# A change to a kernel

A Trainium2 kernel in raw Bass. Each change is traced through the code before it is run; then its result is given, and at the end why.

## The inputs

From the reference program:

~~~python
kernel_name = 'mk_perceiver_d2_seqx_r2_0c2e60'
~~~

The reference program's inputs, by name, type and shape:

~~~text
x: float32 [4, 128, 512]
ctx_1024: float32 [4, 2048, 512]
L0_xattn_Wq: float32 [512, 512]
L0_xattn_bq: float32 [512]
L0_xattn_Wk: float32 [512, 512]
L0_xattn_bk: float32 [512]
L0_xattn_Wv: float32 [512, 512]
L0_xattn_bv: float32 [512]
L0_xattn_Wo: float32 [512, 512]
L0_xattn_bo: float32 [512]
L0_attn_W_in: float32 [2320, 512]
L0_attn_conv_w: float32 [1280, 4]
L0_attn_conv_b: float32 [1280]
L0_attn_dt_bias: float32 [16]
L0_attn_A_log: float32 [16]
L0_attn_D_param: float32 [16]
L0_attn_norm_w: float32 [1024]
L0_attn_W_out: float32 [512, 1024]
L0_ffn_gate_w: float32 [8, 512]
L0_ffn_gate_b: float32 [8]
L0_ffn_expert_bias: float32 [8]
L0_ffn_w1: float32 [8, 512, 2048]
L0_ffn_b1: float32 [8, 2048]
L0_ffn_w2: float32 [8, 2048, 512]
L0_ffn_b2: float32 [8, 512]
L1_xattn_w_q: float32 [512, 512]
L1_xattn_b_q: float32 [512]
L1_xattn_w_kv: float32 [512, 1024]
L1_xattn_b_kv: float32 [1024]
L1_xattn_w_out: float32 [512, 512]
L1_xattn_b_out: float32 [512]
L1_attn_Wq: float32 [512, 512]
L1_attn_bq: float32 [512]
L1_attn_Wk: float32 [512, 512]
L1_attn_bk: float32 [512]
L1_attn_Wv: float32 [512, 512]
L1_attn_bv: float32 [512]
L1_attn_Wo: float32 [512, 512]
L1_attn_bo: float32 [512]
L1_ffn_gate_w: float32 [8, 512]
L1_ffn_w_gate: float32 [8, 256, 512]
L1_ffn_w_up: float32 [8, 256, 512]
L1_ffn_w_down: float32 [8, 512, 256]
~~~

## The kernel

This version passes the check below. Parts that the changes do not touch are left out, as marked.

~~~python
from contextlib import ExitStack
import math
import concourse.bass as bass
from concourse import mybir
F32 = mybir.dt.float32
ALU = mybir.AluOpType
ACT = mybir.ActivationFunctionType
AX = mybir.AxisListType
P = 128
B = 4
T = B * P
D = 512
KD = D // P
# ... lines 14 to 17 left out
H = 16
DK = D // H
G = H // 4
DI = 1024
NS = 128
HD = 64
CB = (DI + 2 * NS) // P
TAPS = 4
# ... lines 26 to 31 stand in the diff
EPS = 1e-5
# ... lines 33 to 39 stand in the diff
NCOL = _n
ROW = {}
_n = 0
for _name, _w in (("bo0", D), ("bv1", D), ("bo1", D), ("bv2", D), ("bo2", D),
# ... lines 44 to 48 left out
class Tiles:
    def __init__(self, sems, plan, banks=8):
        self.ready, self.read = sems[0], {"act": sems[1], "dve": sems[2]}
        self.banks = banks
        self.number, self.reader, self.count = {}, {}, {}
# ... lines 54 to 60 left out
    def bank(self, key):
        return self.number[key] % self.banks
    def wait_free(self, pe, key):
        n = self.number[key] - self.banks
        if n >= 0:
            old = self.keys[n]
            pe.wait_ge(self.read[self.reader[old]], self.count[old])
    def wait_ready(self, eng, key):
        eng.wait_ge(self.ready, self.number[key] + 1)
    def wait_read(self, eng, key):
        eng.wait_ge(self.read[self.reader[key]], self.count[key])
    def signal(self, key):
        return self.read[self.reader[key]]
def build(nc, a, out):
    ctx = ExitStack()
    with ctx:
        def sb(name, shape):
            return ctx.enter_context(nc.sbuf_tensor(name, shape, F32))
        def sem(name):
            return ctx.enter_context(nc.semaphore(name))
        F32R = mybir.dt.float32r
        def overlay(name, at, shape, dt=F32):
            size = 4 * math.prod(shape[1:])
            assert at + size <= OVERLAY, name
            return nc.alloc_sbuf_tensor_at(name, shape, dt, offset=overlay_at + at)
        X = sb("X", [P, B, D])
        xn = sb("xn", [P, B, D])
        cols = sb("cols", [P, NCOL])
        bv0 = sb("bv0", [P, D])
        heads_of = sb("heads_of", [P, 4])
        ident = sb("ident", [P, P])
        ones8 = sb("ones8", [E, P])
        ramp8 = sb("ramp8", [P, E])
# ... lines 94 to 98 left out
        onehot = sb("onehot", [P, B, E])
# ... lines 100 to 106 left out
        KB = 1024
# ... lines 108 to 126 left out
        arena = overlay("arena", 0, [P, ARENA])
        xnT = overlay("xnT", 136 * KB, [P, KD, T])
        rows = overlay("rows", 144 * KB, [P, NROW])
        choiceT = overlay("choiceT", 165 * KB, [E, T])
        choiceE = overlay("choiceE", 167 * KB, [E, 2, T])
        dts = overlay("dts", 171 * KB, [P, 10, B * H])
# ... lines 133 to 138 stand in the diff
            v = arena[0:dt_p, at * 512:at * 512 + n]
            if len(shape) == 2:
                v = v.rearrange("p (a b) -> p a b", a=shape[0])
            if len(shape) == 3:
                v = v.rearrange("p (a b c) -> p a b c", a=shape[0], b=shape[1])
            return v
# ... lines 145 to 156 left out
        GT = part(35, B, P)
        gated = part(48, B, DI)
        gT = part(38, DI // P, T)
# ... lines 160 to 188 stand in the diff
        def row(name):
            return rows[:, ROW[name][0]:ROW[name][1]]
        consts_made = sem("consts_made")
# ... lines 192 to 200 left out
        s2 = [sem("s2_ready"), sem("s2_act"), sem("s2_dve")]
# ... lines 202 to 207 left out
        masks_made = sem("masks_made")
# ... lines 209 to 238 left out
        gated_ready = sem("gated_ready")
        sq_ready = sem("sq_ready")
        dtx_ready = sem("dtx_ready")
        w1_loaded = [sem(f"w1_loaded{n}") for n in range(NW)]
# ... lines 243 to 256 stand in the diff
        sm_probs = sem("sm_probs")
        csum_ready = sem("csum_ready")
        attn_ready = [sem("attn_readyA"), sem("attn_readyB"), sem("attn_readyC")]
# ... lines 260 to 262 left out
        choiceT_ready = sem("choiceT_ready")
        choice_row = sem("choice_row")
        spread = sem("spread")
# ... lines 266 to 271 stand in the diff
        sp_waited = sem("sp_waited")
        def turn_plan(st):
            return [((st, "turn", b), "act") for b in range(B)]
        plan1 = turn_plan("n0") + [(("q0", m), "dve") for m in range(G)]
        tiles1 = Tiles(s1, plan1)
        plan2 = turn_plan("a0") + [(("o0", b), "dve") for b in range(B)] + turn_plan("n1")
# ... lines 278 to 281 left out
        plan2 += [(("gt", b), "dve") for b in range(B)]
        SEG = [(b, q) for b in range(B) for q in range(4)]
        for n, (b, q) in enumerate(SEG):
            plan2 += [(("seg", b, q), "act")]
            if n % 4 == 3:
                plan2 += [(("y", b, 0), "dve"), (("y", b, 1), "dve")]
# ... lines 288 to 294 stand in the diff
            p += [(("k" + st, m), "act") for m in range(G)] + [(("v" + st, b), "dve") for b in range(B)]
            if st == "3":
                p += [("row0", "act")]
# ... lines 298 to 307 left out
        tiles3 = Tiles(s3, plan3)
# ... lines 309 to 320 left out
        def _(sp):
            def wait_in_loop(semaphore, value):
                sp.wait_ge(semaphore, value)
                sp.sem_inc(sp_waited, 1)
            sp.dma_start(X[:], a["x"].rearrange("b p d -> p b d")).then_inc(x_loaded, 16)
            sp.dma_start(cols[:], a["cols"]).then_inc(consts_loaded, 16)
            sp.dma_start(bv0[:], a["bv0"]).then_inc(consts_loaded, 16)
            sp.dma_start(wq0[:], a["wq0"]).then_inc(w0_loaded, 16)
            sp.dma_start(w_raw[:], a["w_kv0"]).then_inc(w_loaded, 16)
            for j in range(NZB):
                sp.dma_start(ctx_raw[:, j], a["ctxT"][0, j]).then_inc(ctx_loaded[j], 16)
            with sp.Fori(0, B - 1) as b:
                for j in range(NZB):
                    wait_in_loop(kv_tile, b * 2 * H + (PROLOGUE + tiles_before(8 + j) + 1))
                    sp.dma_start(ctx_raw[:, j], a["ctxT"][bass.ds(b + 1, 1), j].rearrange("o p k z -> (o p) k z"))\
                      .then_inc(ctx_loaded[j], 16)
            sp.wait_ge(kv_tile, PROLOGUE + 2 * H * B - 12)
            sp.dma_start(wo0, a["wo0"]).then_inc(wo0_loaded, 16)
            for dst, src in ((w_xbc, "w_xbc"), (w_zdt, "w_zdt"), (w_out, "w_out")):
# ... lines 340 to 370 stand in the diff
        def _(pool):
            def near_diagonal(m, start, keep, fill, pattern, channel, made, count):
                pool.memset(m, start).then_inc(made, 1)
                pool.wait_ge(made, count)
                pool.affine_select(out=m, in_=m, compare_op=keep, fill=fill, base=0, pattern=pattern,
                                   channel_multiplier=channel).then_inc(made, 1)
# ... lines 377 to 391 left out
            def split_queries(n, q):
                mask = heads_of[:].unsqueeze(2).to_broadcast([P, 4, P])
                pool.sem_inc(pool_step, 1)
                pool.tensor_tensor(q_hi[:], q, mask, ALU.mult).then_inc(q_hi_made, 1)
                pool.wait_ge(q_hi_made, n + 1)
                pool.sem_inc(pool_step, 1)
                pool.tensor_tensor(q_lo[:], q, q_hi[:].bitcast(F32), ALU.subtract).then_inc(q_rest_made, 1)
                pool.wait_ge(q_rest_made, n + 1)
                pool.tensor_tensor(q_lo[:], q_lo[:].bitcast(F32), mask, ALU.mult).then_inc(q_ready, 1)
# ... lines 401 to 420 left out
            with pool.Fori(0, B - 1) as b:
                batch_splits(b, False)
            batch_splits(B - 1, True)
            pool.wait_ge(o_written, B * G + 2)
# ... lines 425 to 430 stand in the diff
        @block.scalar
        def _(act):
            steps = [0]
            def step(ins):
                steps[0] += 1
                ins.then_inc(act_step, 1)
                act.wait_ge(act_step, steps[0])
# ... lines 438 to 441 left out
            def turn_read(tiles, st, dst):
                for b in range(B):
                    tiles.wait_ready(act, (st, "turn", b))
                    act.activation(dst[:, :, b * P:(b + 1) * P],
                                   ps[:, tiles.bank((st, "turn", b))].rearrange("p (k t) -> p k t", k=KD),
                                   ACT.Copy).then_inc(tiles.read["act"], 1)
            rstd_start(0)
            act.wait_ge(w_loaded, 16)
            for n in range(2):
                act.activation(w_hi[:, n], w_raw[:, n], ACT.Copy).then_inc(w_hi_made, 1)
# ... lines 452 to 457 left out
            def exps(s, i):
                act.wait_ge(max_ready, s + 1)
                act.wait_ge(turned, 4 * s + 4)
                for c in range(2):
                    act.activation(probs[:, c * 1024:(c + 1) * 1024],
                                   ps[:, 2 * c:2 * c + 2].rearrange("p a z -> p (a z)"), ACT.Exp,
                                   bias=negmax[:, i % 2, 0:1], accum_out=rsum[:, (i // 4) % 2, i % 4, c:c + 1])\
# ... lines 465 to 512 left out
            for n, (b, f) in enumerate([(b, f) for b in range(B) for f in range(2)]):
# ... lines 514 to 516 left out
                act.activation(sig[:, n % 4], ps[:, tiles2.bank(("z", b, f))], ACT.Sigmoid).then_inc(z_sig, 1)
# ... lines 518 to 524 left out
            for b in range(B):
                for f in range(2):
                    tiles2.wait_ready(act, ("xt", b, f))
                    act.activation(xtok[:, b, f * 512:(f + 1) * 512], ps[:, tiles2.bank(("xt", b, f))],
                                   ACT.Copy).then_inc(tiles2.read["act"], 1)
            for n, (b, q) in enumerate(SEG):
# ... lines 531 to 533 left out
                act.activation(decay[:, n % 4], ps[:, tiles2.bank(("seg", b, q))], ACT.Exp)\
                   .then_inc(tiles2.read["act"], 1)
            for b in range(B):
                act.wait_ge(gated_ready, b + 1)
                step(act.activation(sqj, gated[:, b], ACT.Square, accum_out=small[:, 4, b:b + 1]))
            act.sem_inc(sq_ready, 1)
# ... lines 540 to 542 left out
            for b in range(B):
                for f in range(2):
                    tiles2.wait_ready(act, ("gturn", b, f))
                    act.activation(gT[:, 4 * f:4 * f + 4, b * P:(b + 1) * P],
                                   ps[:, tiles2.bank(("gturn", b, f))].rearrange("p (k t) -> p k t", k=4),
                                   ACT.Copy).then_inc(tiles2.read["act"], 1)
            rstd_start(2)
# ... lines 550 to 563 stand in the diff
                for m in range(G):
                    tiles3.wait_ready(act, ("k" + st, m))
                    act.activation(kT[:, m], ps[:, tiles3.bank(("k" + st, m))], ACT.Identity,
                                   bias=col(kbias, m)).then_inc(tiles3.read["act"], 1)
                if st == "3":
# ... lines 569 to 572 left out
                    ins.then_inc(tiles3.read["act"], 1)
                for b in range(B):
                    for g in range(G):
                        n = b * G + g
                        base = 0 if st == "3" else B * G
                        act.wait_ge(sm_scaled, base + n + 1)
                        if n >= 1 or st == "4":
                            act.wait_ge(sm_probs, base + n)
                        act.activation(pr[:, n % 4], sc[:, n % 4], ACT.Exp).then_inc(sm_exp, 1)
# ... lines 582 to 584 left out
                        act.activation(prT[:, n % 4], ps[:, tiles3.bank(("t" + st, b, g))], ACT.Copy)\
                           .then_inc(tiles3.read["act"], 1)
# ... lines 587 to 608 left out
        def _(dve):
            steps = [0]
            def step(ins):
                steps[0] += 1
                ins.then_inc(dve_step, 1)
                dve.wait_ge(dve_step, steps[0])
# ... lines 615 to 668 left out
            def context_sum(batch, n):
                j, k = n // 2, slice(n % 2 * 2, n % 2 * 2 + 2)
                dve.wait_ge(ctx_loaded[j], batch * 16 + 16)
                dst = csum_blk[:, j, k] if isinstance(batch, int) else \
# ... lines 673 to 686 left out
            def group_output(n, g, batch):
                def own(ins, k):
# ... lines 689 to 694 left out
                dst = xn[:, batch, g * P:(g + 1) * P] if isinstance(batch, int) else \
                    xn[:, bass.ds(batch, 1), g * P:(g + 1) * P].rearrange("p o t -> p (o t)")
                dve.tensor_tensor(dst.rearrange("p (h d) -> p h d", h=4),
                                  ps[:, 6, g % 2 * P:(g % 2 + 1) * P].rearrange("p (h d) -> p h d", h=4),
                                  osum[:, 2].unsqueeze(2).to_broadcast([P, 4, DK]), ALU.mult).then_inc(o_written, 1)
# ... lines 700 to 724 left out
            with dve.Fori(0, B - 1) as b:
                for i in range(1, H + 1):
                    head(b * H + i, i, b * 2 * H + (PROLOGUE + tiles_before(i)), b)
            for i in range(1, H + 1):
# ... lines 729 to 735 stand in the diff
                tiles2.wait_ready(dve, ("dt", b))
                dve.tensor_tensor(dts[:, 0, b * H:(b + 1) * H], ps[:, tiles2.bank(("dt", b)), 0:H],
                                  row("dt_bias"), ALU.add).then_inc(tiles2.read["dve"], 1)
            tiles2.wait_read(dve, ("dt", B - 1))
            step(dve.tensor_scalar(dts[:, 8], dts[:, 0], -1.0, None, ALU.mult))
            dve.tensor_tensor(dts[:, 1], dts[:, 0], dts[:, 8], ALU.max).then_inc(dt_in, 1)
            dve.wait_ge(dt_step_act, 1)
            dve.tensor_scalar(dts[:, 3], dts[:, 2], 1.0, None, ALU.add).then_inc(dt_in, 1)
# ... lines 744 to 757 left out
            for n, (b, f) in enumerate([(b, f) for b in range(B) for f in range(2)]):
                dve.wait_ge(z_sig, n + 1)
                dve.tensor_tensor(zsil[:, b, f * 512:(f + 1) * 512], ps[:, tiles2.bank(("z", b, f))],
                                  sig[:, n % 4], ALU.mult).then_inc(tiles2.read["dve"], 1)
            preb = pre.rearrange("p m (b t) -> p m b t", b=B)
            def silu(m):
                dve.wait_ge(conv_sig, m + 1)
                dve.tensor_tensor(conv[:, m], conv[:, m], sig[:, m % 4], ALU.mult).then_inc(conv_ready, 1)
# ... lines 766 to 769 left out
                step(dve.tensor_scalar(cm, preb[:, m, :, 0:P], col("conv_w", m * TAPS), None, ALU.mult))
                for k in range(1, TAPS):
                    step(dve.scalar_tensor_tensor(cm, preb[:, m, :, k:k + P], col("conv_w", m * TAPS + k), cm,
                                                  ALU.mult, ALU.add))
                dve.tensor_scalar(cm, cm, col("conv_b", m), None, ALU.add).then_inc(conv_acc, 1)
# ... lines 775 to 820 left out
            dve.tensor_scalar(small[:, 5], small[:, 4], 1.0 / DI, EPS, ALU.mult, ALU.add).then_inc(dt_in, 1)
            dve.wait_ge(sq_ready, 2)
            newton(small[:, 5], small[:, 6], small[:, 7])
            for b in range(B):
                dve.scalar_tensor_tensor(gated[:, b], gated[:, b], small[:, 6, b:b + 1], row("norm_w"),
                                         ALU.mult, ALU.mult).then_inc(gated_ready, 1)
            add_output(tiles2, "mo")
            layernorm(2)
            def gating(tiles, st, bias):
                for b in range(B):
                    tiles.wait_ready(dve, (st, b))
                    o = slice(b * E, (b + 1) * E)
                    src = ps[:, tiles.bank((st, b)), 0:E]
# ... lines 834 to 837 left out
                    ins.then_inc(tiles.read["dve"], 1)
# ... lines 839 to 847 left out
                step(dve.tensor_tensor(view(2), view(0), topv[:, 0].unsqueeze(2).to_broadcast([P, B, E]),
                                       ALU.is_equal))
                step(dve.tensor_tensor(view(3), view(2), ramp8[:].unsqueeze(1).to_broadcast([P, B, E]), ALU.mult))
                step(dve.tensor_reduce(topv[:, 2], view(3), AX.X, ALU.max))
                step(dve.tensor_tensor(view(1), view(3), topv[:, 2].unsqueeze(2).to_broadcast([P, B, E]),
# ... lines 853 to 875 stand in the diff
                    tiles3.wait_ready(dve, ("q" + st, m))
                    dve.tensor_scalar(qT[:, m], ps[:, tiles3.bank(("q" + st, m))], col(qbias, m),
                                      1.0 if st == "3" else QSCALE, ALU.add, ALU.mult)\
                       .then_inc(tiles3.read["dve"], 1)
                for b in range(B):
                    tiles3.wait_ready(dve, ("v" + st, b))
                    dve.tensor_tensor(vt[:, b], ps[:, tiles3.bank(("v" + st, b))], row(vbias), ALU.add)\
                       .then_inc(tiles3.read["dve"], 1)
                if st == "4":
# ... lines 885 to 887 left out
                    dve.memset(v0[0:1], 0.0).then_inc(o_ready, 1)
                S4 = lambda v: v.rearrange("p (h z) -> p h z", h=4)
                base = 0 if st == "3" else B * G
                for b in range(B):
                    for g in range(G):
                        n = b * G + g
                        tiles3.wait_ready(dve, ("s" + st, b, g))
                        src = ps[:, tiles3.bank(("s" + st, b, g))]
                        s4, mx = sc[:, n % 4], negmax[:, n % 2]
                        if st == "3":
                            step(dve.tensor_tensor(S4(s4), S4(src), causal[:], ALU.add))
                            step(dve.tensor_reduce(mx, S4(s4), AX.X, ALU.max))
                            dve.tensor_tensor(S4(s4), S4(s4), mx.unsqueeze(2).to_broadcast([P, 4, P]),
                                              ALU.subtract).then_inc(sm_scaled, 1)
                        else:
                            step(dve.tensor_reduce(mx, S4(src), AX.X, ALU.max))
                            dve.tensor_tensor(S4(s4), S4(src), mx.unsqueeze(2).to_broadcast([P, 4, P]),
                                              ALU.subtract).then_inc(sm_scaled, 1)
                        dve.wait_ge(sm_scaled, base + n + 1)
                        dve.sem_inc(tiles3.read["dve"], 1)
# ... lines 908 to 916 left out
                    src = ps[:, tiles3.bank(("pv" + st, b))]
# ... lines 918 to 951 left out
            with dve.Fori(0, E // 2) as i:
                for n in range(2):
# ... lines 954 to 960 left out
                    for m in range(IB):
                        dve.wait_ge(g_sig, i * 4 + n * 2 + m + 1)
                        dve.tensor_tensor(huF[n][:, m], ps[:, m], sgF[n][:, m], ALU.mult).then_inc(hu_step, 1)
                        dve.wait_ge(hu_step, i * 4 + n * 2 + m + 1)
                        dve.wait_ge(gu_tile, i * 8 + n * 4 + m * 2 + 2)
                        dve.tensor_tensor(huF[n][:, m], huF[n][:, m], ps[:, 2], ALU.mult).then_inc(hu_ready, 1)
            dve.wait_ge(expert_done, E + 2)
            for b in range(B):
                dve.tensor_copy(X[:, b], ps[:, 4 + b]).then_inc(y_added, 1)
        @block.tensor
        def _(pe):
            def turn(tiles, st, src, wait):
                for b in range(B):
# ... lines 974 to 978 left out
                    ins.then_inc(tiles.ready, 1)
            def by_channel(tiles, key, w, m, xT, width=P):
# ... lines 981 to 984 left out
                ins.then_inc(tiles.ready, 1)
            def by_token(tiles, key, xT, b, w, lo, hi, chunks=KD):
# ... lines 987 to 990 left out
                ins.then_inc(tiles.ready, 1)
            pe.sem_inc(kv_read, 1)
            pe.sem_inc(probs_ready, 2)
            pe.sem_inc(turned, 4)
            pe.sem_inc(probsT_read["act"], 1)
# ... lines 996 to 1003 stand in the diff
            pe.wait_ge(consts_made, 9)
            turn(tiles1, "n0", xn, lambda b: pe.wait_ge(xn_ready[0], b + 1))
            tiles1.wait_read(pe, ("n0", "turn", B - 1))
# ... lines 1007 to 1049 left out
            def values(s, i, n, q):
# ... lines 1051 to 1054 left out
                at, d = g % 2 * P + r * DK, g % 2 * P + r * DK
# ... lines 1056 to 1060 left out
            def head(s, i, n, tile, before=True, scores=True, project=True, more_values=True):
                vt, pair = value_tiles(i)
                vt = vt if more_values else []
# ... lines 1064 to 1096 left out
            for i in range(1, H + 1):
                head((B - 1) * H + i, i, (B - 1) * G, (B - 1) * 2 * H + PROLOGUE + tiles_before(i), scores=i < H,
                     project=i < H - G, more_values=i < 8)
# ... lines 1100 to 1128 left out
            for n, (b, q) in enumerate(SEG):
# ... lines 1130 to 1135 left out
                ins.then_inc(tiles2.ready, 1)
                if n % 4 == 3:
                    pe.wait_ge(dtx_ready, b + 1)
                    for f in range(2):
# ... lines 1140 to 1146 left out
                        ins.then_inc(tiles2.ready, 1)
            for b in range(B):
                pe.wait_ge(gated_ready, B + b + 1)
                for f in range(2):
# ... lines 1151 to 1155 left out
                    ins.then_inc(tiles2.ready, 1)
            for b in range(B):
                tiles2.wait_read(pe, ("gturn", b, 1))
                by_token(tiles2, ("mo", b), gT, b, w_out, 0, D, chunks=DI // P)
            turn(tiles2, "n2", xn, lambda b: pe.wait_ge(xn_ready[2], b + 1))
            tiles2.wait_read(pe, ("n2", "turn", B - 1))
            g0 = cols[:, COL["gate0"][0]:COL["gate0"][1]].rearrange("p (k e) -> p k e", k=KD)
# ... lines 1163 to 1200 stand in the diff
                    by_channel(tiles3, ("k" + st, m), wk, m, kvT)
                for b in range(B):
                    by_token(tiles3, ("v" + st, b), kvT, b, wv, 0, D)
                if st == "3":
# ... lines 1205 to 1210 left out
                    ins.then_inc(tiles3.ready, 1)
# ... lines 1212 to 1216 left out
                base = 0 if st == "3" else B * G
                for b in range(B):
                    for r in range(4):
# ... lines 1220 to 1226 left out
                        ins.then_inc(tiles3.ready, 1)
                        key = ("t" + st, b, r)
                        pe.wait_ge(sm_exp, base + n + 1)
# ... lines 1230 to 1285 left out
def _cols(v):
    return v.reshape(-1, 128).T
# ... lines 1288 to 1290 left out
def kernel(**inputs):
# ... lines 1292 to 1300 left out
    arrays = {
        "x": v["x"],
        "ctxT": ctx.reshape(B, NZB, ZB, KD, P).transpose(0, 1, 4, 3, 2),
        "ctx_head": ctx[:, :P].reshape(B, P, KD, P).transpose(3, 2, 0, 1).reshape(P, KD, T),
        "wq0": _chunks(v["L0_xattn_Wq"].T),
        "w_kv0": np.stack([_chunks(v[n].T) for n in ("L0_xattn_Wk", "L0_xattn_Wv")], axis=1),
        "bv0": np.broadcast_to(v["L0_xattn_bv"], (P, D)),
        "wo0": _chunks(v["L0_xattn_Wo"].T),
# ... lines 1309 to 1315 stand in the diff
        "woA": _chunks(v["L1_xattn_w_out"]),
        "wqB": _chunks(v["L1_attn_Wq"].T), "wkB": _chunks(v["L1_attn_Wk"].T),
        "wvB": _chunks(v["L1_attn_Wv"].T), "woB": _chunks(v["L1_attn_Wo"].T),
        "wg": v["L1_ffn_w_gate"].transpose(0, 2, 1).reshape(E, KD, P, I1).transpose(0, 2, 1, 3),
        "wu": v["L1_ffn_w_up"].transpose(0, 2, 1).reshape(E, KD, P, I1).transpose(0, 2, 1, 3),
        "wd": v["L1_ffn_w_down"].transpose(0, 2, 1).reshape(E, IB, P, D).transpose(0, 2, 1, 3),
    }
    conv_w = v["L0_attn_conv_w"].reshape(CB, P, TAPS).transpose(1, 0, 2).reshape(P, CB * TAPS)
    gates = [v[n].T.reshape(KD, P, E).transpose(1, 0, 2).reshape(P, KD * E) for n in ("L0_ffn_gate_w", "L1_ffn_gate_w")]
# ... lines 1325 to 1331 stand in the diff
        v["L0_ffn_gate_b"], v["L0_ffn_expert_bias"]])[None], (P, NROW))
    arrays = {f"in_{n}": np.ascontiguousarray(x) for n, x in arrays.items()}
    assert arrays["in_cols"].shape == (P, NCOL)
# ... lines 1335 to 1341 left out
~~~

## The check

Each version is built for the chip and then run in the instruction-level simulator with its race detector on. The run must end, and the outputs must be finite and agree with the reference within bounds. A version can fail by a data race, a semaphore race, a deadlock, NaN or inf, wrong values, a read of memory that it has not written, or a refusal by the build. The simulator fills memory that was never written with NaN and refuses most reads of bytes that still belong to an earlier tile. The race detector takes semaphore waits and drains, with what follows from them, as order. Queue order serves between TensorE's matmuls and transposes, except in the row-tile case below; on another engine it does not order a compute instruction's write after an earlier compute instruction's read, whatever the distance. It also counts as data races, when nothing orders them, two engines on one PSUM bank and 32-partition quadrant, reads included; two matmuls from different row tiles of one tiling mode into one bank and quadrant; and two Pool instructions in which different Q7 cores both read or both write the same 16 partitions, the cores being counted from each operand's start partition. A wait on an engine's compute instruction covers its earlier compute instructions. Most reads of SBUF or PSUM bytes last written under another tensor's name are refused, padding included.

## Change 1, to the kernel above

~~~diff
--- before.py
+++ after.py
@@ -26,6 +26,8 @@
 E = 8
 FF = 2048
 FQ = FF // 4
+MORE = (T - 1) // P
+TILES = E + MORE
 I1 = 256
 IB = I1 // P
 MASK = 1.0e12
@@ -33,7 +35,7 @@
 COL = {}
 _n = 0
 for _name, _w in (("bq0", 4), ("bk0", 4), ("bq1", 4), ("bk1", 4), ("bv1x", 4), ("bq2", 4), ("bk2", 4),
-                  ("conv_w", CB * TAPS), ("conv_b", CB), ("b1", E * FF // P),
+                  ("conv_w", CB * TAPS), ("conv_b", CB),
                   ("gate0", KD * E), ("gate1", KD * E)):
     COL[_name] = (_n, _n + _w)
     _n += _w
@@ -133,6 +135,14 @@
         causal = overlay("causal", 174 * KB, [P, 4, P])
         upper = overlay("upper", 176 * KB, [P, P])
         later = overlay("later", 177 * KB, [P, P])
+        count = overlay("count", 178 * KB, [P, P])
+        ones = overlay("ones", 178 * KB + 512, [P, P])
+        own = overlay("own", 179 * KB, [P, 8])
+        route = overlay("route", 180 * KB, [P, 8, 2 * E])
+        rank = overlay("rank", 181 * KB, [P, 2, B, E])
+        slot = overlay("slot", 182 * KB, [P, B])
+        expert = overlay("expert", 182 * KB + 64, [P, 4])
+        expert_int = overlay("expert_int", 182 * KB + 96, [P, 4], mybir.dt.int32)
         def part(at, *shape, dt_p=P):
             n = math.prod(shape)
             assert at * 512 + n <= ARENA, (at, shape)
@@ -160,29 +170,33 @@
         xtok = part(60, B, DI)
         sqj = part(36, DI)
         NW = 4
-        w1q = [part(4 * n, KD, FQ) for n in range(NW)]
-        w2q = [part(4 * (NW + n), 4, D) for n in range(NW)]
-        hT = [part(8 * NW + 4 * n, 4, T) for n in range(2)]
-        b2 = part(8 * NW + 8, D, dt_p=E)
-        onehotT = part(8 * NW + 9, T, dt_p=E)
-        onecol = part(8 * NW + 10, B)
-        wqA, wkA, wvA, woA = (part(4 * n, KD, D) for n in range(4))
-        wqB, wkB, wvB, woB = (part(16 + 4 * n, KD, D) for n in range(4))
-        ctx_head = part(32, KD, T)
-        qT = part(36, G, T)
-        kT = part(40, G, T)
-        vt = part(44, B, D)
-        v0 = part(48, B, D)
-        sc = part(52, 4, 4 * P)
+        w1q = [overlay(f"w1q{n}", 4 * n * (KD * FQ + 8), [P, KD * FQ + 4])[:] for n in range(NW)]
+        w2q = [part(at, 4, D) for at in (27, 31, 56, 60)]
+        hT = [part(36 + n, 4, P) for n in range(2)]
+        xg = part(38, KD, P)
+        pick = part(39, B, P)
+        put = part(40, T)
+        y_tile = part(41, D)
+        slot_row = part(42, T)
+        slot_diag = part(43, B, P)
+        b2 = part(44, D, dt_p=E)
+        onehotT = part(45, T, dt_p=E)
+        wqA, wkA, wvA, woA, ctx_head = (part(at, KD, D) for at in (17, 21, 48, 52, 64))
+        wqB, wkB, wvB, woB = (part(4 * n, KD, D) for n in range(4))
+        qT = part(25, G, T)
+        kT = part(29, G, T)
+        vt = part(33, B, D)
+        v0 = part(37, B, D)
+        sc = part(41, 4, 4 * P)
         pr = part(56, 4, 4 * P)
         prT = part(60, 4, 4 * P)
         o1 = part(64, B, D)
-        wg = [part(6 * n, KD, I1) for n in range(2)]
-        wu = [part(6 * n + 2, KD, I1) for n in range(2)]
-        wd = [part(6 * n + 4, IB, D) for n in range(2)]
-        xsT = [part(16 + 4 * n, KD, T) for n in range(2)]
-        sgF = [part(24 + 2 * n, IB, T) for n in range(2)]
-        huF = [part(28 + 2 * n, IB, T) for n in range(2)]
+        wg = [part(at, KD, I1) for at in (17, 48)]
+        wu = [part(at, KD, I1) for at in (19, 50)]
+        wd = [part(at, IB, D) for at in (21, 52)]
+        xsT = [part(25 + 4 * n, KD, T) for n in range(2)]
+        sgF = [part(33 + 2 * n, IB, T) for n in range(2)]
+        huF = [part(37 + 2 * n, IB, T) for n in range(2)]
         ps = ctx.enter_context(nc.psum_tensor("ps", [P, 8, 512], F32))
         def col(name, i=0):
             return cols[:, COL[name][0] + i:COL[name][0] + i + 1]
@@ -243,14 +257,21 @@
         w2_loaded = [sem(f"w2_loaded{n}") for n in range(NW)]
         b2_loaded = sem("b2_loaded")
         onehot_ready = sem("onehot_ready")
-        col_copied = sem("col_copied")
-        b2_product = sem("b2_product")
-        hu_step = sem("hu_step")
-        h_tile = sem("h_tile")
+        experts_known = sem("experts_known")
+        diag_ready = sem("diag_ready")
+        pick_ready = sem("pick_ready")
+        put_ready = sem("put_ready")
+        tile_step = sem("tile_step")
+        gathered = sem("gathered")
+        xg_ready = sem("xg_ready")
+        h_quarter = sem("h_quarter")
         h_written = sem("h_written")
         quarter_done = sem("quarter_done")
+        y_written = sem("y_written")
+        combined = sem("combined")
         y_added = sem("y_added")
-        wDE_loaded = sem("wDE_loaded")
+        wD_loaded = sem("wD_loaded")
+        wE_loaded = sem("wE_loaded")
         o_ready = sem("o_ready")
         sm_scaled = sem("sm_scaled")
         sm_exp = sem("sm_exp")
@@ -266,6 +287,7 @@
         xs_ready = sem("xs_ready")
         gu_tile = sem("gu_tile")
         g_sig = sem("g_sig")
+        hu_step = sem("hu_step")
         hu_ready = sem("hu_ready")
         expert_done = sem("expert_done")
         stored = sem("stored")
@@ -288,7 +310,7 @@
         plan2 += [(("gturn", b, f), "act") for b in range(B) for f in range(2)]
         plan2 += [(("mo", b), "dve") for b in range(B)]
         plan2 += turn_plan("n2") + [(("gate0", b), "dve") for b in range(B)]
-        plan2 += [("oneT", "act")]
+        plan2 += [("rank", "dve"), ("oneT", "act"), ("slot_row", "dve")]
         tiles2 = Tiles(s2, plan2)
         def small_plan(st):
             p = turn_plan("n" + st) + [(("q" + st, m), "dve") for m in range(G)]
@@ -340,31 +362,39 @@
                 sp.dma_start(dst, a[src]).then_inc(wB_loaded, 16)
             sp.wait_ge(o_written, B * G + 2)
             sp.dma_start(rows[:], a["rows"]).then_inc(rows_loaded, 16)
-            sp.wait_ge(tiles2.ready, tiles2.number[("mo", B - 1)] + 1)
+            def quarter_loads(e, q):
+                sp.dma_start(w1q[q], a["w1"][bass.ds(e, 1), q].rearrange("o p f -> (o p) f"))\
+                  .then_inc(w1_loaded[q], 16)
+                sp.dma_start(w2q[q], a["w2"][bass.ds(e, 1), q].rearrange("o p k f -> (o p) k f"))\
+                  .then_inc(w2_loaded[q], 16)
+            sp.wait_ge(gated_ready, B)
+            for q in range(4):
+                quarter_loads(0, q)
             sp.wait_ge(tiles2.read["dve"], tiles2.count[("mo", B - 1)])
             sp.dma_start(b2, a["b2"]).then_inc(b2_loaded, 16)
-            with sp.Fori(0, E) as e:
+            for dst, src in ((ctx_head, "ctx_head"), (wqA, "wqA"), (wkA, "wkA"), (wvA, "wvA"), (woA, "woA")):
+                sp.dma_start(dst, a[src]).then_inc(wD_loaded, 16)
+            def tile_loads(t, e):
                 for q in range(4):
-                    wait_in_loop(quarter_done, e * 4 + q + 1)
-                    sp.dma_start(w1q[q % NW], a["w1"][bass.ds(e, 1), q].rearrange("o p k f -> (o p) k f"))\
-                      .then_inc(w1_loaded[q % NW], 16)
-                    sp.dma_start(w2q[q % NW], a["w2"][bass.ds(e, 1), q].rearrange("o p k f -> (o p) k f"))\
-                      .then_inc(w2_loaded[q % NW], 16)
-            sp.wait_ge(quarter_done, 4 * E + NW)
-            sp.wait_ge(y_added, E + 1)
-            sp.dma_start(ctx_head, a["ctx_head"]).then_inc(wDE_loaded, 16)
-            for dst, src in ((wqA, "wqA"), (wkA, "wkA"), (wvA, "wvA"), (woA, "woA"),
-                             (wqB, "wqB"), (wkB, "wkB"), (wvB, "wvB"), (woB, "woB")):
-                sp.dma_start(dst, a[src]).then_inc(wDE_loaded, 16)
+                    wait_in_loop(h_written, t * 4 + q + 1)
+                    wait_in_loop(quarter_done, t * 4 + q + 1)
+                    quarter_loads(e, q)
+            with sp.Fori(1, E) as t:
+                tile_loads(t, t)
+            sp.wait_ge(experts_known, 1)
+            with sp.Fori(E, TILES) as t:
+                tile_loads(t, sp.value_load(expert_int[0:1, bass.ds(t - E, 1)], min_val=0, max_val=E - 1))
+            sp.wait_ge(h_written, 4 * TILES + 4)
+            for dst, src in ((wqB, "wqB"), (wkB, "wkB"), (wvB, "wvB"), (woB, "woB")):
+                sp.dma_start(dst, a[src]).then_inc(wE_loaded, 16)
             sp.wait_ge(tiles3.ready, tiles3.number[("o3", B - 1)] + 1)
-            sp.wait_ge(tiles3.ready, tiles3.number[("o4", B - 1)] + 1)
             with sp.Fori(0, E // 2) as i:
                 for n in range(2):
                     wait_in_loop(expert_done, i * 2 + n + 1)
                     for dst, src in ((wg[n], "wg"), (wu[n], "wu"), (wd[n], "wd")):
                         sp.dma_start(dst, a[src][bass.ds(i * 2 + n, 1)].rearrange("o p k f -> (o p) k f"))\
                           .then_inc(wF_loaded[n], 16)
-            sp.wait_ge(y_added, E + 1 + B)
+            sp.wait_ge(y_added, 2 * B)
             sp.dma_start(out.rearrange("b p d -> p b d"), X[:]).then_inc(stored, 16)
             sp.wait_ge(stored, 16)
         @block.gpsimd
@@ -425,6 +455,11 @@
             near_diagonal(upper[:], 1.0, ALU.is_ge, 0.0, [[1, P]], -1, masks_made, 1)
             near_diagonal(later[:], 1.0, ALU.is_gt, 0.0, [[-1, P]], 1, masks_made, 3)
             near_diagonal(causal[:], 0.0, ALU.is_gt, -MASK, [[0, 4], [-1, P]], 1, masks_made, 5)
+            pool.memset(ones[:], 1.0).then_inc(masks_made, 1)
+            pool.iota(count[:], [[1, P]], base=0, channel_multiplier=0, allow_small_or_imprecise_dtypes=True)\
+                .then_inc(masks_made, 1)
+            pool.iota(own[:], [[0, 8]], base=0, channel_multiplier=1, allow_small_or_imprecise_dtypes=True)\
+                .then_inc(masks_made, 1)
             pool.wait_ge(tiles2.ready, tiles2.number[("o0", B - 1)] + 1)
             pool.memset(pre.rearrange("p m (b t) -> p m b t", b=B)[:, :, :, 0:TAPS - 1], 0.0)\
                 .then_inc(pad_zero, 1)
@@ -550,14 +585,19 @@
             turn_read(tiles2, "n2", xnT)
             tiles2.wait_ready(act, "oneT")
             act.activation(onehotT, ps[0:E, tiles2.bank("oneT")], ACT.Copy).then_inc(tiles2.read["act"], 1)
-            with act.Fori(0, E) as e:
+            def tile_tokens(t):
+                act.wait_ge(gathered, t + 1)
+                act.activation(xg, ps[:, 3].rearrange("p (k s) -> p k s", k=KD), ACT.Copy).then_inc(xg_ready, 1)
+            tile_tokens(0)
+            with act.Fori(0, TILES) as t:
                 for q in range(4):
-                    act.wait_ge(quarter_done, e * 4 + q - 1 + NW)
+                    act.wait_ge(h_quarter, t * 4 + q + 1)
+                    act.wait_ge(quarter_done, t * 4 + q + 3)
                     for m in range(4):
-                        act.wait_ge(h_tile, e * 16 + q * 4 + m + 1)
-                        act.activation(hT[q % 2][:, m], ps[:, m % 2], ACT.Relu,
-                                       bias=cols[:, bass.ds(e * 16 + (COL["b1"][0] + 4 * q + m), 1)])\
-                           .then_inc(h_written, 1)
+                        ins = act.activation(hT[q % 2][:, m], ps[:, q % 2, m * P:(m + 1) * P], ACT.Relu,
+                                             bias=w1q[q][:, KD * FQ + m:KD * FQ + m + 1])
+                    ins.then_inc(h_written, 1)
+                tile_tokens(t + 1)
             def small_attention(st, norm, kbias, wait_w):
                 rstd_start(norm)
                 turn_read(tiles3, "n" + st, xnT)
@@ -729,7 +769,7 @@
                 head((B - 1) * H + i, i, (B - 1) * 2 * H + PROLOGUE + tiles_before(i), B - 1, scores=i < H,
                      project=i < H - G, values=i < 8, more_context=False)
             dve.wait_ge(rows_loaded, 16)
-            dve.wait_ge(masks_made, 6)
+            dve.wait_ge(masks_made, 9)
             add_output(tiles2, "o0", "bo0")
             layernorm(1)
             for b in range(B):
@@ -853,23 +893,68 @@
                                        ALU.is_equal))
             gating(tiles2, "gate0", True)
             dve.tensor_copy(onehot[:].rearrange("p b e -> p (b e)"), gat[:, 1]).then_inc(onehot_ready, 1)
-            dve.wait_ge(onehot_ready, 1)
-            with dve.Fori(0, E) as e:
-                dve.wait_ge(y_added, e + 1)
-                dve.tensor_copy(onecol, onehot[:, :, bass.ds(e, 1)].rearrange("p b o -> p (b o)"))\
-                   .then_inc(col_copied, 1)
-                dve.wait_ge(col_copied, e + 1)
-                dve.wait_ge(quarter_done, (e + 1) * 4 + NW)
-                for b in range(B):
-                    ins = dve.scalar_tensor_tensor(X[:, b], ps[:, 4 + b], onecol[:, b:b + 1], X[:, b],
-                                                   ALU.mult, ALU.add)
-                ins.then_inc(y_added, 1)
-            for b in range(B):
-                dve.wait_ge(b2_product, b + 1)
-                if b == 0:
-                    dve.wait_ge(y_added, E + 1)
-                ins = dve.tensor_tensor(X[:, b], ps[:, b], X[:, b], ALU.add)
-            step(ins)
+            bank = tiles2.bank("rank")
+            R = ps[:, bank, 0:B * E].rearrange("p (b e) -> p b e", b=B)
+            tokens, extra, jump = route[:, 0, 0:E], route[:, 1, 0:E], route[:, 4, 0:E]
+            def by_batch(v):
+                return v.unsqueeze(1).to_broadcast([P, B, E])
+            step(dve.memset(route[:, 2:4], 0.0))
+            tiles2.wait_ready(dve, "rank")
+            step(dve.tensor_copy(tokens, ps[:, bank, B * E:(B + 1) * E]))
+            step(dve.tensor_scalar(extra, tokens, float(P), None, ALU.is_gt))
+            for m in range(2, MORE + 1):
+                step(dve.scalar_tensor_tensor(extra, tokens, float(m * P), extra, ALU.is_gt, ALU.add))
+            step(dve.tensor_copy(route[:, 2, E:2 * E], extra))
+            for at, d in ((2, 1), (3, 2), (2, 4)):
+                step(dve.tensor_tensor(route[:, 5 - at, E:2 * E], route[:, at, E:2 * E],
+                                       route[:, at, E - d:2 * E - d], ALU.add))
+            upto = route[:, 3, E:2 * E]
+            v = route[:, 5:5 + MORE, 0:E]
+            step(dve.tensor_tensor(v, upto.unsqueeze(1).to_broadcast([P, MORE, E]),
+                                   count[:, 0:MORE].unsqueeze(2).to_broadcast([P, MORE, E]), ALU.is_le))
+            step(dve.tensor_reduce(expert[:, 0:MORE], v, AX.X, ALU.add))
+            step(dve.tensor_scalar(expert[:, 0:MORE], expert[:, 0:MORE], E - 1.0, None, ALU.min))
+            dve.tensor_copy(expert_int[:, 0:MORE], expert[:, 0:MORE]).then_inc(experts_known, 1)
+            step(dve.tensor_tensor(jump, upto, extra, ALU.subtract))
+            step(dve.scalar_tensor_tensor(jump, jump, -1.0, ramp8[:], ALU.add, ALU.add))
+            step(dve.tensor_scalar(rank[:, 0], R, float(P), None, ALU.is_gt))
+            step(dve.tensor_tensor(rank[:, 0], rank[:, 0], by_batch(jump), ALU.mult))
+            step(dve.tensor_tensor(rank[:, 0], rank[:, 0], by_batch(ramp8[:]), ALU.subtract))
+            dve.scalar_tensor_tensor(rank[:, 1], rank[:, 0], float(P), R, ALU.mult, ALU.add)\
+               .then_inc(tiles2.read["dve"], 1)
+            tiles2.wait_read(dve, "rank")
+            step(dve.tensor_tensor(rank[:, 0], rank[:, 1], onehot[:], ALU.mult))
+            step(dve.tensor_reduce(slot[:], rank[:, 0], AX.X, ALU.add))
+            step(dve.tensor_scalar(slot[:], slot[:], E * P - 1.0, None, ALU.add))
+            dve.tensor_tensor(slot_diag, ident[:].unsqueeze(1).to_broadcast([P, B, P]),
+                              slot[:].unsqueeze(2).to_broadcast([P, B, P]), ALU.mult).then_inc(diag_ready, 1)
+            def pick_tile():
+                dve.tensor_tensor(pick, count[:].unsqueeze(1).to_broadcast([P, B, P]),
+                                  slot[:].unsqueeze(2).to_broadcast([P, B, P]), ALU.is_equal).then_inc(pick_ready, 1)
+            def put_tile():
+                dve.tensor_scalar(put, slot_row, own[:, 0:1], None, ALU.is_equal).then_inc(put_ready, 1)
+            pick_tile()
+            tiles2.wait_ready(dve, "slot_row")
+            dve.tensor_copy(slot_row, ps[:, tiles2.bank("slot_row")]).then_inc(tiles2.read["dve"], 1)
+            tiles2.wait_read(dve, "slot_row")
+            put_tile()
+            with dve.Fori(0, TILES) as t:
+                dve.wait_ge(gathered, t + 1)
+                dve.wait_ge(pick_ready, t + 1)
+                dve.tensor_scalar(slot[:], slot[:], -float(P), None, ALU.add).then_inc(tile_step, 1)
+                dve.wait_ge(tile_step, t * 2 + 1)
+                pick_tile()
+                dve.wait_ge(quarter_done, t * 4 + 8)
+                dve.wait_ge(combined, t + 1)
+                dve.tensor_copy(y_tile, ps[:, 2]).then_inc(y_written, 1)
+                dve.wait_ge(combined, t + 2)
+                dve.wait_ge(put_ready, t + 1)
+                dve.tensor_scalar(own[:, 0:1], own[:, 0:1], float(P), None, ALU.add).then_inc(tile_step, 1)
+                dve.wait_ge(tile_step, t * 2 + 2)
+                put_tile()
+            for b in range(B):
+                dve.tensor_copy(X[:, b], ps[:, 4 + b]).then_inc(y_added, 1)
+            dve.wait_ge(y_added, B)
             def small_attention(st, norm, qbias, vbias, obias):
                 layernorm(norm)
                 for m in range(G):
@@ -996,8 +1081,9 @@
             pe.sem_inc(probsT_read["dve"], 1)
             pe.sem_inc(o_written, 2)
             pe.sem_inc(quarter_done, NW)
-            pe.sem_inc(h_written, 2)
-            pe.sem_inc(y_added, 1)
+            pe.sem_inc(h_written, 4)
+            pe.sem_inc(y_written, 1)
+            pe.sem_inc(combined, 1)
             pe.sem_inc(expert_done, 2)
             pe.sem_inc(spread, 2)
             pe.sem_inc(hu_ready, 4)
@@ -1163,38 +1249,71 @@
             for b in range(B):
                 by_token(tiles2, ("gate0", b), xnT, b, g0, 0, E)
             pe.wait_ge(onehot_ready, 1)
+            tiles2.wait_free(pe, "rank")
+            for b in range(B + 1):
+                out_b = ps[:, tiles2.bank("rank"), b * E:(b + 1) * E]
+                for n in range(min(b, B - 1) + 1):
+                    ins = pe.matmul(out_b, upper[:] if n == b else ones[:], onehot[:, n],
+                                    start=(n == 0), stop=(n == min(b, B - 1)))
+            ins.then_inc(tiles2.ready, 1)
             tiles2.wait_free(pe, "oneT")
             for b in range(B):
                 ins = pe.transpose(ps[0:E, tiles2.bank("oneT"), b * P:(b + 1) * P], onehot[:, b], ident[:])
             ins.then_inc(tiles2.ready, 1)
+            def gather(t):
+                pe.wait_ge(pick_ready, t + 1)
+                for k in range(KD):
+                    for b in range(B):
+                        ins = pe.matmul(ps[:, 3, k * P:(k + 1) * P], xn[:, b, k * P:(k + 1) * P], pick[:, b],
+                                        start=(b == 0), stop=(b == B - 1))
+                ins.then_inc(gathered, 1)
+            def hidden(t, q):
+                pe.wait_ge(w1_loaded[q], t * 16 + 16)
+                pe.wait_ge(h_written, t * 4 + q + 3)
+                for m in range(4):
+                    for k in range(KD):
+                        ins = pe.matmul(ps[:, q % 2, m * P:(m + 1) * P], w1q[q][:, k * FQ + m * P:k * FQ + (m + 1) * P],
+                                        xg[:, k], start=(k == 0), stop=(k == KD - 1))
+                ins.then_inc(h_quarter, 1)
+            def project(t, q):
+                pe.wait_ge(w2_loaded[q], t * 16 + 16)
+                pe.wait_ge(h_written, t * 4 + q + 5)
+                if q == 0:
+                    pe.wait_ge(y_written, t + 1)
+                for m in range(4):
+                    ins = pe.matmul(ps[:, 2], hT[q % 2][:, m], w2q[q][:, m],
+                                    start=(q == 0 and m == 0), stop=(q == 3 and m == 3))
+                ins.then_inc(quarter_done, 1)
+            pe.wait_ge(diag_ready, 1)
+            tiles2.wait_free(pe, "slot_row")
+            pe.matmul(ps[:, tiles2.bank("slot_row")], ones[:], slot_diag.rearrange("p b t -> p (b t)"),
+                      start=True, stop=True).then_inc(tiles2.ready, 1)
+            tiles2.wait_read(pe, "slot_row")
+            gather(0)
             tiles2.wait_read(pe, "oneT")
-            tiles2.wait_read(pe, ("gate0", B - 1))
-            with pe.Fori(0, E) as e:
+            pe.wait_ge(b2_loaded, 16)
+            for b in range(B):
+                pe.matmul(ps[:, 4 + b], ident[:], X[:, b], start=True, stop=False)
+                pe.matmul(ps[:, 4 + b], onehotT[:, b * P:(b + 1) * P], b2, start=False, stop=True)
+            with pe.Fori(0, TILES) as t:
+                pe.wait_ge(xg_ready, t + 1)
+                hidden(t, 0)
                 for q in range(4):
-                    pe.wait_ge(w1_loaded[q % NW], (e + 1) * 16)
-                    for m in range(4):
-                        pe.wait_ge(h_written, e * 16 + q * 4 + m + 1)
-                        for k in range(KD):
-                            ins = pe.matmul(ps[:, m % 2], w1q[q % NW][:, k, m * P:(m + 1) * P], xnT[:, k],
-                                            start=(k == 0), stop=(k == KD - 1))
-                        ins.then_inc(h_tile, 1)
-                    if q == 0:
-                        pe.wait_ge(y_added, e + 1)
-                    pe.wait_ge(w2_loaded[q % NW], (e + 1) * 16)
-                    pe.wait_ge(h_written, e * 16 + q * 4 + 4 + 2)
-                    for b in range(B):
-                        for m in range(4):
-                            ins = pe.matmul(ps[:, 4 + b], hT[q % 2][:, m, b * P:(b + 1) * P], w2q[q % NW][:, m],
-                                            start=(q == 0 and m == 0), stop=(q == 3 and m == 3))
-                    ins.then_inc(quarter_done, 1)
-            pe.wait_ge(b2_loaded, 16)
-            for b in range(B):
-                pe.matmul(ps[:, b], onehotT[:, b * P:(b + 1) * P], b2, start=True, stop=True)\
-                  .then_inc(b2_product, 1)
+                    if q < 3:
+                        hidden(t, q + 1)
+                    project(t, q)
+                gather(t + 1)
+                pe.wait_ge(y_written, t + 2)
+                pe.wait_ge(put_ready, t + 1)
+                for b in range(B):
+                    ins = pe.matmul(ps[:, 4 + b], put[:, b * P:(b + 1) * P], y_tile, start=False, stop=False,
+                                    skip_group_check=True)
+                ins.then_inc(combined, 1)
+            pe.wait_ge(xg_ready, TILES + 1)
             def small_attention(st, norm, wq, wk, wv, wo, kvT):
                 turn(tiles3, "n" + st, xn, lambda b: pe.wait_ge(xn_ready[norm], b + 1))
                 tiles3.wait_read(pe, ("n" + st, "turn", B - 1))
-                pe.wait_ge(wDE_loaded, 9 * 16)
+                pe.wait_ge(*((wD_loaded, 5 * 16) if st == "3" else (wE_loaded, 4 * 16)))
                 for m in range(G):
                     by_channel(tiles3, ("q" + st, m), wq, m, xnT)
                 for m in range(G):
@@ -1309,7 +1428,8 @@
         "w_xbc": _chunks(w_in[:, d_xbc:d_dt]),
         "w_zdt": _chunks(np.concatenate([w_in[:, :DI], w_in[:, d_dt:]], axis=1)),
         "w_out": _chunks(v["L0_attn_W_out"].T),
-        "w1": v["L0_ffn_w1"].reshape(E, KD, P, 4, FQ).transpose(0, 3, 2, 1, 4),
+        "w1": np.concatenate([v["L0_ffn_w1"].reshape(E, KD, P, 4, FQ).transpose(0, 3, 2, 1, 4).reshape(E, 4, P, KD * FQ),
+                              v["L0_ffn_b1"].reshape(E, 4, 4, P).transpose(0, 1, 3, 2)], axis=3),
         "w2": v["L0_ffn_w2"].reshape(E, 4, 4, P, D).transpose(0, 1, 3, 2, 4),
         "b2": v["L0_ffn_b2"],
         "wqA": _chunks(v["L1_xattn_w_q"]), "wkA": _chunks(kvw[:, :D]), "wvA": _chunks(kvw[:, D:]),
@@ -1325,7 +1445,7 @@
     arrays["cols"] = np.concatenate([
         _cols(v["L0_xattn_bq"]), _cols(v["L0_xattn_bk"]), _cols(v["L1_xattn_b_q"]), _cols(kvb[:D]), _cols(kvb[D:]),
         _cols(v["L1_attn_bq"]), _cols(v["L1_attn_bk"]), conv_w, _cols(v["L0_attn_conv_b"]),
-        _cols(v["L0_ffn_b1"].reshape(-1)), *gates], axis=1)
+        *gates], axis=1)
     arrays["rows"] = np.broadcast_to(np.concatenate([
         v["L0_xattn_bo"], kvb[D:], v["L1_xattn_b_out"], v["L1_attn_bv"], v["L1_attn_bo"],
         v["L0_attn_norm_w"], np.repeat(v["L0_attn_D_param"], HD), v["L0_attn_dt_bias"], v["L0_attn_A_log"],
~~~

### Trace

1. Hunks in order.
 - Constants: `MORE = (T - 1) // P` = 3, `TILES` = 11; `b1` leaves `cols`.
 - Overlays at 178 to 182 KB: `count`, `ones`, `own`, `route`, `rank`, `slot`, `expert`, `expert_int`.
 - Arena map redrawn; `w1q` becomes four overlays with four bias columns.
 - Semaphores for tiled routing; `wDE_loaded` split in two.
 - `plan2` gains `rank` and `slot_row`.
 - SP: earlier loads, expert id by `value_load`.
 - Pool: a memset and two iotas.
 - ACT: `xg` copy and hidden quarters.
 - DVE: slot arithmetic, pick and put loops.
 - PE: gather, hidden, project, combine; banks 0 to 7.
 - Host: biases appended to `w1`.

2. Sizes. `w1q` stride is 4*(2048+8) = 8224 bytes, so `w1q3` ends at 24672+8208 = 32880. `wqA` starts at 17*2048 = 34816. In 512-word units `w2q` holds 27-35 and 56-64, `hT` 36-37, `xg` to `onehotT` 38-45, `wvA`/`woA` 48-56, `ctx_head` 64-68. No two live expert buffers overlap. The last new overlay ends at 182 KB + 112 bytes. `OVERLAY` and the allocations at lines 108 to 126 are left out, so this bound cannot be confirmed.

3. Does an early load overwrite live data? SP waits `gated_ready, B` and loads units 0-16, 27-35 and 56-64. `gated` (48-56), `sqj` (36-38) and `gT` (38-46) lie outside. `xtok` (60-68) feeds the SSM values, whose last product precedes `gated`. The placement of `w_out` and the DVE line raising `gated_ready` are left out. `wqA` and the rest wait for the DVE read of the last `mo`, which follows the PE reads of `gT` and `w_out`.

4. Names. The arena's first units are last written as `w1q{n}`. `wqB` to `woB` are rewritten whole, units 0-16, under the arena after `h_written` reaches 4*11+4 = 48. That is 4 preset plus 44 by ACT, and each follows the PE reads of its `w1q`. No read under a stale name is visible.

5. Do `o1` and `ctx_head`, both at 64, clash? `ctx_head` feeds k and v of stage 3, issued on PE before the scores; `o1` is written only from later `pv` tiles. The second FFN's weights at 17-23 and 48-54 wait for the last `o3`, after which wqA to woA have been read. They avoid `qT` (25-29), `vt` and `wqB`.

6. Masks. Three `near_diagonal` calls give 6; memset and two iotas make 9, matching `dve.wait_ge(masks_made, 9)`. PE reads `ones` only after `onehot_ready`, which DVE raises after that wait. The Pool writes all start at partition 0, so the same core owns the same partitions.

7. Rank values. `upper[p,j]` is 1 for j >= p, so `R` is an inclusive count; earlier batches add through `ones`. Group 4 sums all four batches: tokens per expert. The five groups run one after another in one bank; a start clears bits, not data, as the Trainium skill's PSUM page states.

8. Prefix. Rows 2 and 3 are zeroed; shifts 1, 2, 4 go 2 to 3, 3 to 2, 2 to 3, and `upto` reads row 3. `v` is rows 5 to 7, counting experts with `upto <= j`, which is the owner of extra tile j. The min with 7 covers idle tiles. At most 3 extra tiles arise from 512 tokens.

9. Slots. With `ramp8` = 8-e, as first-maximum selection requires (its setup is left out), R <= 128 gives 128*(8-ramp)+R-1 = 128e+R-1. A larger R gives 128*(8+start-1)+R-1, the proper extra tile. Idle slots have zero columns in `pick` and no match in `put`, so their finite output is multiplied by 0.

10. DVE hazards. Does dropping `dve.wait_ge(onehot_ready, 1)` expose `onehot`? `wait_ready(dve, "rank")` follows a PE wait on it. `slot` is rewritten only after `pick_ready >= t+1`, which also covers the earlier `slot_diag` read. `own` waits `put_ready >= t+1`. `rank[:, 0]` is reused after `wait_read(dve, "rank")`. The vector operations reading PSUM take one PSUM tensor each.

11. Hidden trips. `h_written` starts at 4. At t=0, q=0 and 1 need 3 and 4, and pass; q=2 needs 5, so ACT has read bank 0. At t=5, q=2 needs 25, real 21: quarter index 20, the previous use of bank 0. At t=10, q=3 needs 46, real 42: index 41. `project(t,q)` needs t*4+q+5, so its own `hT` is written. ACT waits `quarter_done >= t*4+q+3`, real 4t+q-1, so the previous reader of that `hT` half finished. PE issues hidden q+1 before project q; neither waits on the other's successor, so no cycle forms.

12. `xg` and bank 3. ACT copies tile t+1 after `gathered >= t+2`; that gather follows every `hidden(t, ...)` on PE. PE rewrites bank 3 only after `xg_ready >= t+1`. DVE rewrites `pick` after `gathered >= t+1`.

13. Bank 2 and combine. DVE waits `quarter_done >= 4t+8`, real 4t+4, and copies; PE reopens bank 2 at `y_written >= t+2`. `y_tile` waits `combined >= t+1` with one preset, so the previous combine ended. `put` waits `combined >= t+2`. At t=10 this is 12 = 1+11, and combine 10 lies behind `gather(11)`, so `xn` may be rewritten. Final copies of banks 4-7 follow it.

14. Accumulation. Banks 4-7 get one start each, with `ident` times `X`, then b2, then non-start adds. No later start touches them before the copy, so their bits stay set. The K=8 product starts at row 0. `skip_group_check=True` stands on the adds made after stop.

15. Entry to the loop: can `gather(0)` hit `oneT` in bank 3 before ACT reads it? It waits `slot_row`, not `oneT`. The printed `plan2` entries outside the gap come in multiples of four, but lines 278 to 281 are left out; a gap count divisible by four puts `rank` at 0 or 4 and `oneT` at 1 or 5. Banks 4-7 wait for `oneT` explicitly; `hidden` waits `xg_ready`, behind `oneT` on ACT.

16. SP loops. At t=1, q=0 the waits are 5 and 5, meaning tile 0's quarter 0 was read by PE and ACT. At t=10, q=3 they are 44, real 40. Each quarter's load n+1 is issued after load n was consumed, so `w1_loaded[q] >= 16t+16` is unambiguous. `expert_int` is read after `experts_known`, index t-E in 0..2.

17. Host and tail. `w1` rows become 2048+4 and the bias index `KD * FQ + m` matches the transpose. `y_added` gets 4 then 4, and SP waits 8. PE waits `xg_ready` 12 before tiles3 takes the banks.

18. No fault follows from the printed lines. The riskiest new access is the loop rewrite of `xg`, `pick` and `put`; `dve.wait_ge(combined, t + 2)`, `dve.wait_ge(gathered, t + 1)` and `act.wait_ge(gathered, t + 1)` close it. The unseen overlay limit and early-load map remain the chief risk. The forecast is a pass.

Verdict before the run: it passes the check (chance of passing: 80 in 100).

### Result

The version failed with a data race.

~~~text
PsumBankConflict: PSUM bank conflict (core 0): PE WRITE(ps) and the earlier Activation READ(ps) both use PSUM bank 3, partitions 0-31, and nothing orders them: the earlier instruction is Activation instruction #446 and engine PE is only synchronized with Activation instructions through #445.
Prior Instruction I-1381 : ACT Activation wait:S[s2_ready]>=92 out=[dt.float32@arena_67_set+23040:[[34816, 8], [1, 512]]] in=[dt.float32@ps_set+1536:[[4096, 8], [1, 512]], 0, 1, 0] func=ActivationFunctionType.Copy  update:S[s2_act]++1
Current Instruction I-7968 :  PE Matmult wait:S[pick_ready]>=1 out=[dt.float32@ps_set+1536:[[4096, 128], [1, 128]]] in=[dt.float32@arena_67_set+19968:[[34816, 128], [1, 128]], dt.float32@xn_set:[[2048, 128], [1, 128]]] start_tensor_calc=True stop_tensor_calc=False tile_size=(128, 128) tile_position=(0, 0) 
~~~

## Trying a fix

The message names PE's first gather matmul, which waits only `pick_ready` >= 1 and writes `ps` bank 3 (offset 1536 = 3 * 512), against ACT's copy of `oneT` from that bank. ACT waits `s2_ready` >= 92, so `oneT` is tile 91 and 91 % 8 = 3. Tiles `rank` and `slot_row` are 90 and 92, in banks 2 and 4. Before `gather(0)` PE waits for DVE's read of `slot_row`, which says nothing of ACT; `tiles2.wait_read(pe, "oneT")` stands one line too late. Step 15 of the trace asked this but guessed bank 1 or 5. The added order `gather(0)`, then that wait, sets it off. One repair is to put ACT's read before the gather. Moving the existing wait up does so and still covers `onehotT`. Entries into banks 0, 2 and 4 to 7 follow waits covering their readers.

~~~diff
--- before.py
+++ after.py
@@ -1290,6 +1290,6 @@
                       start=True, stop=True).then_inc(tiles2.ready, 1)
             tiles2.wait_read(pe, "slot_row")
+            tiles2.wait_read(pe, "oneT")
             gather(0)
-            tiles2.wait_read(pe, "oneT")
             pe.wait_ge(b2_loaded, 16)
             for b in range(B):
~~~

PE now passes ACT's `s2_act` increment for `oneT` before its first write to bank 3, and later gathers are held by `xg_ready`. No count or space changes. ACT copies `oneT` before `tile_tokens(0)`, so it needs nothing from `gather(0)` and no cycle arises. The remaining risk is a second fault hidden behind this early stop: the tile loop, the dynamic expert loads or the redrawn arena, part of whose earlier use is left out. Chance of passing: 83 in 100.

The patched version passed the check.

The run confirms that `tiles2.wait_read(pe, "oneT")` before `gather(0)` removes the reported race and that the check shows no second fault behind it; the patched version was not run on a chip. The patch cures the fault. It gives up only the freedom for the first gather to start before ACT's copy of `oneT`, which is the order the bank needs. All of change 1 otherwise stays, and the printed lines show no other place to mend.

## Why change 1 failed

The rule is the checker's: two engines on one PSUM bank and quadrant need an order, reads included. Before the change PE's first writes after the `oneT` transposes, in the expert loop, stood behind `tiles2.wait_read(pe, "oneT")`, so no fixed bank could be rewritten ahead of ACT's copy.

On a chip the hazard is real. The Trainium skill's PSUM page says overlapping accesses to one bank and quadrant raise `PSUM_COLLISION` and colliding reads return wrong data. A gather ahead of the copy would also replace the one-hot rows used in the b2 product. The DVE chain probably lets ACT finish first, but nothing guarantees it (not run).

The trace in hindsight. Step 15 asked the right question and closed it on an assumption: "a gap count divisible by four puts `rank` at 0 or 4 and `oneT` at 1 or 5". The gap holds 30 tiles, which four does not divide.

The printed consumers pointed there beforehand: 8 `z`, 8 `xt` and 4 `dt` tiles, plus channel tiles that `CB` = (1024 + 256) / 128 = 10 suggests, likely make the 30. The printed plan entries add 12 before the gap and 48 after it, up to `rank`: 4 `gt`, 16 `seg`, 8 `y`, 8 `gturn`, and 4 each of `mo`, `n2` and `gate0`. That totals 90, the number that the message bears out.

Even without the count, a wait for a bank's reader directly after a new fixed-bank write was the place to doubt. Step 18 then listed the loop rewrites as riskiest and left this entry out.

To carry over. When a change adds a write to a fixed PSUM bank beside a rotating bank plan, count the plan entries modulo the bank count and check that a wait, direct or through other waits, orders the other engines' last accesses to that bank before the first new write.
